# A change to a kernel

A Trainium2 kernel in raw Bass. Each change is traced through the code before it is run; then its result is given, and at the end why.

## The inputs

The reference program's inputs, by name, type and shape:

~~~text
x: float32 [12500, 16]
src: int32 [400000]
dst: int32 [400000]
edge_attr_8: float32 [400000, 8]
L1_gnn_node_enc_w0: float32 [16, 64]
L1_gnn_node_enc_b0: float32 [64]
L1_gnn_node_enc_w1: float32 [64, 64]
L1_gnn_node_enc_b1: float32 [64]
L1_gnn_node_enc_g: float32 [64]
L1_gnn_node_enc_beta: float32 [64]
L1_gnn_edge_enc_w0: float32 [8, 64]
L1_gnn_edge_enc_b0: float32 [64]
L1_gnn_edge_enc_w1: float32 [64, 64]
L1_gnn_edge_enc_b1: float32 [64]
L1_gnn_edge_enc_g: float32 [64]
L1_gnn_edge_enc_beta: float32 [64]
L1_gnn_edge_blk_w0: float32 [2, 192, 64]
L1_gnn_edge_blk_b0: float32 [2, 64]
L1_gnn_edge_blk_w1: float32 [2, 64, 64]
L1_gnn_edge_blk_b1: float32 [2, 64]
L1_gnn_edge_blk_g: float32 [2, 64]
L1_gnn_edge_blk_beta: float32 [2, 64]
L1_gnn_node_blk_w0: float32 [2, 128, 64]
L1_gnn_node_blk_b0: float32 [2, 64]
L1_gnn_node_blk_w1: float32 [2, 64, 64]
L1_gnn_node_blk_b1: float32 [2, 64]
L1_gnn_node_blk_g: float32 [2, 64]
L1_gnn_node_blk_beta: float32 [2, 64]
L1_gnn_dec_w0: float32 [64, 64]
L1_gnn_dec_b0: float32 [64]
L1_gnn_dec_w1: float32 [64, 16]
L1_gnn_dec_b1: float32 [16]
~~~

## The kernel

This version passes the check below. Parts that the changes do not touch are left out, as marked.

~~~python
from contextlib import ExitStack, contextmanager
from functools import partial
import concourse.bass as bass
from concourse import mybir
ALU = mybir.AluOpType
ACT = mybir.ActivationFunctionType
AX_X = mybir.AxisListType.X
F32 = mybir.dt.float32
BF16 = mybir.dt.bfloat16
F16 = mybir.dt.float16
I32 = mybir.dt.int32
U32 = mybir.dt.uint32
P = 128
N_NODES, N_EDGES, X_DIM, E_DIM, D, OUT_DIM, STEPS = 12500, 400000, 16, 8, 64, 16, 2
TILES = 4
CHUNK = TILES * P
ROUND = 2 * CHUNK
WIN = 64
# ... lines 19 to 28 left out
XROW = 64
XG = 32
# ... lines 31 to 34 left out
QUAD = 4
# ... lines 36 to 51 left out
PER = 7
# ... lines 53 to 73 left out
class Slot:
    def __init__(self, m, b):
        self.m, self.b = m, b
    def back(self, k):
        q = self.b - k
        return Slot(self.m + q // QUAD, q % QUAD)
    def exists(self):
        return not isinstance(self.m, int) or self.m >= 0
# ... lines 82 to 85 left out
    def half(self):
        return self.b % 2
def wait(eng, sem, slot, per=1):
    if slot.exists():
        eng.wait_ge(sem, slot.n * per + per)
def landed(eng, sems, slot, per=16):
    if slot.exists():
        eng.wait_ge(sems[slot.b], slot.m * per + per)
def held(eng, passed):
    eng.sem_inc(passed, 1)
# ... lines 96 to 137 left out
def gnn_kernel(nc, x, src, dst, edge_attr, w, out):
    with ExitStack() as ctx:
        def sb(name, shape, dt=F32):
            return ctx.enter_context(nc.sbuf_tensor(name, shape, dt))
# ... lines 142 to 161 left out
        ident = sb("ident", [P, P])
# ... lines 163 to 240 left out
        with ExitStack() as c1:
# ... lines 242 to 263 left out
            red = c1.enter_context(nc.sbuf_tensor("red_x", [P, P], F32))
# ... lines 265 to 275 left out
            with nc.Block() as block:
# ... lines 277 to 296 left out
                def _(act):
# ... lines 298 to 310 left out
                    nc.scalar.activation(rinv[:, :], red[:, :], ACT.Sqrt, bias=eps_c[:, 0:1], scale=1.0 / X_DIM).then_inc(s_dev, 1)
# ... lines 312 to 380 left out
                def _(pe):
                    pe.wait_ge(s_far, 1)
                    nc.tensor.matmul(far_ps[0:1, 0:P], far[:, 0:1], ident[:, :], start=True, stop=True).then_inc(s_far_row, 1)
# ... lines 384 to 409 left out
def sort_by_window(nc, src, dst, edge_attr, src_d, dst_d, attr_d, base_d, count_sb, row_f, part_f, ident):
    with ExitStack() as ctx:
        def sb(name, shape, dt=F32):
            return ctx.enter_context(nc.sbuf_tensor("so_" + name, shape, dt))
        def ps(name):
            return ctx.enter_context(nc.psum_tensor("so_ps_" + name, [P, 512], F32))
# ... lines 416 to 423 left out
        before = sb("before", [P, P])
# ... lines 425 to 441 left out
        passed = sem("passed")
        attr_v = edge_attr.rearrange("(p t) c -> p t c", t=N_TILES)
        with nc.Block() as block:
# ... lines 445 to 496 left out
            def _(pe):
                sort = pe.value_load(count_sb[0:1, 0:1], min_val=0, max_val=1)
                with pe.If(sort > 0):
# ... lines 500 to 514 left out
                    for q in range(2):
                        nc.tensor.matmul(rank_ps[0:1, P * q:P * q + P], start[:, q:q + 1], ident[:, :], start=True, stop=True)
                    for half in range(2):
                        c = slice(MAX_ROUNDS * half, MAX_ROUNDS * half + MAX_ROUNDS)
                        for q in range(2):
                            ins = nc.tensor.matmul(base_ps[half][0:1, 0:MAX_ROUNDS], ones[:, 0:1], begun[q][:, c],
# ... lines 521 to 531 left out
            def _(dve):
                v = nc.vector
                sort = dve.value_load(count_sb[0:1, 0:1], min_val=0, max_val=1)
                with dve.If(sort > 0):
# ... lines 536 to 555 left out
                    step(v.tensor_scalar(size_i[:, :], size_i[:, :], CHUNK - 1, None, ALU.add))
# ... lines 557 to 564 left out
                    step(v.tensor_scalar(cursor[:, :], rank_ps[0:1, 0:W], float(CHUNK), None, ALU.mult))
                    for half in range(2):
                        step(v.tensor_scalar(base_f[:, MAX_ROUNDS * half:MAX_ROUNDS * half + MAX_ROUNDS],
                                             base_ps[half][0:1, 0:MAX_ROUNDS], float(WIN), float(-WIN), ALU.mult, ALU.add))
                    v.tensor_scalar(base[:, :], base_f[:, :], float(LAST_BASE), None, ALU.min).then_inc(based, 1)
                    def place(t, first):
                        if not first:
                            dve.wait_ge(curs_ok, t + 1)
                            for arrived in put:
                                dve.wait_ge(arrived, t * 16)
                                held(dve, passed)
# ... lines 576 to 580 left out
                        v.tensor_tensor(picked[:, :], onehot[:, :], rank_ps[:, 0:W], ALU.mult).then_inc(pos_step, 1)
                        dve.wait_ge(pos_step, t * 2 + 1)
                        v.tensor_reduce(pos_f[:, :], picked[:, :], AX_X, ALU.add).then_inc(pos_step, 1)
                        dve.wait_ge(pos_step, t * 2 + 2)
                        v.tensor_copy(pos[:, :], pos_f[:, :]).then_inc(pos_ok, 1)
                        v.tensor_tensor(cursor[:, :], cursor[:, :], more_ps[0:1, 0:W], ALU.add).then_inc(curs_ok, 1)
# ... lines 587 to 589 left out
def edge_lists(nc, src_d, dst_d, base_d, local_d, key_d, x_parts, digit_d, xh_d, xg_d, base_sb, deg, row_f, row_bf, part_f, ident, count_sb, agg, idx_all, loc_all,
               gr, g_in, edge_attr, attr_d, s_at, weight_parts):
    with ExitStack() as ctx:
        def sb(name, shape, dt=F32):
            return ctx.enter_context(nc.sbuf_tensor("el_" + name, shape, dt))
# ... lines 595 to 614 left out
        rs, left = sb("rs", [P, P]), sb("left", [P, P])
# ... lines 616 to 623 left out
        t_ps = ctx.enter_context(nc.psum_tensor("el_tps", [P, 512], F32))
# ... lines 625 to 630 left out
        passed, agg_zero = sem("passed"), sem("agg_zero")
# ... lines 632 to 641 left out
        with nc.Block() as block:
# ... lines 643 to 652 left out
            def _(sp):
                sp.dma_start(base_row[:, :], base_d.rearrange("(k c) -> k c", k=MAX_BLOCKS)).then_inc(base_in, 16)
                sp.dma_start(base_sb[0:1, :], base_d.rearrange("(a c) -> a c", a=1)).then_inc(base_in, 16)
                def rows(k):
                    at = bass.ds(k, 1)
                    if later(k):
                        for waited, value in ((rows_f, k), (srow_ok, k)):
                            sp.wait_ge(waited, value)
                            held(sp, passed)
# ... lines 662 to 665 left out
                def store(k):
                    at = bass.ds(k, 1)
                    sp.wait_ge(lists_ok, k + 1)
                    held(sp, passed)
# ... lines 670 to 677 left out
                def spread(r):
                    if r >= 3:
                        sp.wait_ge(hot_ok, r - 2)
                    sp.dma_start(hi_bc[r % 3][0:NHI, :], digit_d[r:r + 1, :].broadcast_to([NHI, ROUND])).then_inc(bc_in[r % 3], 16)
# ... lines 682 to 701 left out
                held(sp, passed)
                sp.wait_ge(rows_out, 32)
            @block.scalar
            def _(act):
                def body(k):
# ... lines 707 to 714 left out
                    nc.scalar.activation(local_f[:, :], drow[:, :], ACT.Identity, bias=minus_base[:, bass.ds(k, 1)]).then_inc(rows_f, 1)
# ... lines 716 to 718 left out
                    nc.scalar.activation(idx_all[:, bass.ds(k * P, P)], t_ps[:, 0:P], ACT.Copy)
                    nc.scalar.activation(loc_all[:, bass.ds(k * P, P)], t_ps[:, P:2 * P], ACT.Copy).then_inc(lists_ok, 1)
                act.wait_ge(base_turned, 1)
                nc.scalar.activation(minus_base[:, :], t_ps[:, 0:MAX_BLOCKS], ACT.Copy).then_inc(base_ok, 1)
# ... lines 723 to 739 left out
                nc.scalar.activation(agg[:, :], zero_col[:, 0:1].broadcast_to([P, NODES]), ACT.Copy).then_inc(agg_zero, 1)
                act.wait_ge(agg_zero, 1)
                act.wait_ge(most_ok, 1)
                nc.scalar.activation(rs[:, :], rs[:, :], ACT.Sqrt).then_inc(root_ok, 1)
# ... lines 744 to 753 left out
                for i in range(3):
                    for half in range(2):
                        if i:
                            act.wait_ge(part_left, 2 * i - 1 + half)
                        nc.scalar.activation(x_parts[:, i, 2 * half:2 * half + 2, :].rearrange("p c m -> p (c m)"),
                                             halves_of[half].rearrange("p c h d -> p (c h d)"), ACT.Copy).then_inc(part_cut, 1)
            @block.vector
            def _(dve):
# ... lines 762 to 768 left out
                v.tensor_scalar(base_f[:, :, :], base_row[:, :].rearrange("p (c t) -> p c t", t=1).broadcast_to([MAX_BLOCKS, C_BLOCK, TILES]),
                                float(LAST_BASE), -1.0, ALU.min, ALU.mult).then_inc(base_made, 1)
                v.tensor_scalar(base_sb[:, :], base_sb[:, :], LAST_BASE, None, ALU.min).then_inc(base_made, 1)
                def one_hot(to, of, n, a, b):
                    return v.tensor_tensor(to[:, 0:n * (b - a)].rearrange("p (t a b) -> p t a b", t=b - a, b=2),
                                           row_bf[:, 0:n].rearrange("p (t a b) -> p t a b", t=1, b=2).broadcast_to([P, b - a, n // 2, 2]),
                                           of[:, a:b, :].rearrange("p t (a b) -> p t a b", a=1).broadcast_to([P, b - a, n // 2, 2]), ALU.is_equal)
# ... lines 776 to 788 left out
                def body(k, odd):
# ... lines 790 to 799 left out
                    v.tensor_copy(lo_b[:, :, :], s_lo[:, :].rearrange("p (t b) -> p t b", b=1).broadcast_to([P, P, 2]))
                    v.tensor_copy(hi_b[:, :, :], s_hi[:, :].rearrange("p (t b) -> p t b", b=1).broadcast_to([P, P, 2])).then_inc(digits_ok, 1)
# ... lines 802 to 819 left out
                v.tensor_scalar(rs[:, :], deg[:, :], 1.0, None, ALU.max).then_inc(most_ok, 1)
                dve.wait_ge(root_ok, 1)
                v.reciprocal(rs[:, :], rs[:, :]).then_inc(inverse_ok, 1)
                dve.wait_ge(inverse_ok, 1)
                dve.wait_ge(hx_in, 16)
                for q in half_cols:
                    v.tensor_tensor(hx[0:NHI, q, :], hx[0:NHI, q, :], rs[0:NHI, q].rearrange("p (r j) -> p r j", j=1).broadcast_to(
                        [NHI, P // 2, X_DIM]), ALU.mult).then_inc(rows_ok, 1)
# ... lines 828 to 832 left out
                of = rs
# ... lines 834 to 845 left out
                def pick(r):
# ... lines 847 to 849 left out
                    for j in range(PER):
                        at, to = 8 * r + j, PER * r + ring_place(j)
                        ins = v.scalar_tensor_tensor(unsummed[:, r % 2, j, :], row_f[:, :], lo_e[:, at:at + 1],
                                                     z_ps[r % 2][:, j // TILES, P * (j % TILES):P * (j % TILES) + P], ALU.is_equal, ALU.mult,
                                                     accum_out=fac[:, to:to + 1])
                    ins.then_inc(picked_ok, 1)
                def rest_of_table(i, half):
                    dve.wait_ge(part_cut, 2 * i + half + 1)
                    left = halves_of[half].rearrange("p c h d -> p (c h d)")
                    v.tensor_tensor(left, left, x_parts[:, i, 2 * half:2 * half + 2, :].rearrange("p c m -> p (c m)"),
                                    ALU.subtract).then_inc(part_left, 1)
                def scale(k):
# ... lines 862 to 866 left out
                    v.tensor_tensor(rows, rows, fac[:, PER * first:PER * last].rearrange("p (r j) -> p r j", j=1).broadcast_to(
                        [P, PER * (last - first), X_DIM]), ALU.mult).then_inc(scaled, 1)
# ... lines 869 to 875 left out
                for r in range(EARLY):
# ... lines 877 to 881 left out
                    if r % per_block == 2 and r > per_block:
                        scale(r // per_block - 1)
                scale(LIST_BLOCKS - 1)
                dve.wait_ge(scaled, LIST_BLOCKS)
            @block.tensor
            def _(pe):
                pe.wait_ge(base_made, 1)
                nc.tensor.transpose(t_ps[:, 0:MAX_BLOCKS], base_f[:, :, :].rearrange("p c t -> p (c t)"),
                                    ident[0:MAX_BLOCKS, 0:MAX_BLOCKS]).then_inc(base_turned, 1)
                pe.wait_ge(zero_ok, 3)
                nc.tensor.matmul(d_ps[0:NHI, 0:P], zeros[:, 0:NHI], zeros[:, :], start=True, stop=False, skip_group_check=True)
                def body(k, odd):
# ... lines 894 to 899 left out
                    nc.tensor.transpose(t_ps[:, 0:P], srow_f[:, :], ident[:, :])
                    nc.tensor.transpose(t_ps[:, P:2 * P], local_f[:, :], ident[:, :]).then_inc(tr_done, 1)
# ... lines 902 to 935 left out
def norm_rows(nc, dve_step, act_step, h, t_in, sq, red, rinv, eps_c, n, var_ok=None):
    v = nc.vector
    bc = lambda a: a.rearrange("p (r j) -> p r j", j=1).broadcast_to([P, n, X_DIM])
    dve_step(v.tensor_reduce(red, t_in, AX_X, ALU.add))
    dve_step(v.tensor_scalar(red, red, 1.0 / X_DIM, None, ALU.mult))
    dve_step(v.tensor_tensor(h, t_in, bc(red), ALU.subtract))
    dve_step(v.tensor_tensor(sq, h, h, ALU.mult))
    ins = v.tensor_reduce(red, sq, AX_X, ALU.add)
# ... lines 944 to 947 left out
    act_step(lambda: nc.scalar.activation(rinv, red, ACT.Sqrt, bias=eps_c[:, 0:1], scale=1.0 / X_DIM))
    dve_step(v.reciprocal(rinv, rinv))
    dve_step(v.tensor_tensor(h, h, bc(rinv), ALU.mult))
# ... lines 951 to 955 left out
class NodeTiles:
    def __init__(self, nc, sem, n_ps, more_ps, buf, agg, vecs, ident, eps_c, one_bf, mlp, w_in, w_mid, b1, w_agg=None, proj=None, tables=None,
                 x=None, x2_d=None, was_d=None, new_d=None, dec=None):
        self.nc, self.n_ps, self.buf, self.agg, self.vecs, self.ident, self.eps_c, self.one_bf = (
            nc, n_ps, buf, agg, vecs, ident, eps_c, one_bf)
# ... lines 961 to 965 left out
        (self.in_ok, self.part_ok, self.part_in, self.din_ok, self.root_ok, self.var_ok, self.dev_ok, self.hn_ok, self.tin_ok, self.ht_ok,
         self.pre, self.h_ok, self.y_ok, self.red_ok, self.sd_ok, self.t_ok, self.turned, self.new_ok, self.o_ok, self.copied,
         self.last_copied, self.hpre, self.hd_ok, self.out_ok, self.dstep, self.hstep, self.y_in, self.sq_ok, self.r_ok) = (sem("n_" + k) for k in (
             "was_in", "part_ok", "part_turned", "din_ok", "root_ok", "var_ok", "dev_ok", "hn_ok", "tin_ok", "ht_ok",
             "pre", "h_ok", "y_ok", "red_ok", "sd_ok", "t_ok", "turned", "new_ok", "o_ok", "copied",
             "last_copied", "hpre", "hd_ok", "stores_out", "dve_step", "hn_step", "y_in", "sq_ok", "r_ok"))
    def col(self, what):
        c = vcol(self.mlp, what)
        return self.vecs[:, c:c + 1]
# ... lines 975 to 994 left out
    def act_dev(self, act, u):
        wait_u(act, self.var_ok, u)
        self.nc.scalar.activation(self.buf["dev"][:, :], self.buf["var"][:, :], ACT.Sqrt, bias=self.eps_c[:, 0:1],
                                  scale=1.0 / X_DIM).then_inc(self.dev_ok, 1)
    def act_silu(self, act, u):
        wait_u(act, self.pre, u)
        self.nc.scalar.activation(self.buf["h"][:, :], self.n_ps[:, :], ACT.Silu, bias=self.col("b0")).then_inc(self.h_ok, 1)
    def act_sd(self, act, u):
        wait_u(act, self.red_ok, u)
        self.nc.scalar.activation(self.buf["sd"][:, :], self.buf["red"][:, :], ACT.Sqrt, bias=self.eps_c[:, 0:1],
                                  scale=1.0 / D).then_inc(self.sd_ok, 1)
    def act_decode(self, act, u):
        wait_u(act, self.hpre, u)
        self.nc.scalar.activation(self.buf["hd"][:, :], self.n_ps[:, :], ACT.Silu,
                                  bias=self.vecs[:, DEC_B0:DEC_B0 + 1]).then_inc(self.hd_ok, 1)
# ... lines 1010 to 1026 left out
    def pe_part(self, pe, u):
# ... lines 1028 to 1030 left out
        for q in range(2):
            for i in range(TILES):
                k = XG * (TILES * q + i)
                ins = self.nc.tensor.matmul(self.n_ps[:, k:k + XG], self.buf["part"][r, q, P * i:P * i + P], self.ident[r, r],
                                            start=True, stop=True)
        ins.then_inc(self.part_in, 1)
    def pe_turn_in(self, pe, u):
        wait_u(pe, self.hn_ok, u)
        for i in range(TILES):
            ins = self.nc.tensor.transpose(self.n_ps[0:32, P * i:P * i + P],
                                           self.buf["hn"][:, i, :, :].rearrange("p q c -> p (q c)"), self.ident[:, :])
# ... lines 1042 to 1063 left out
    def pe_turn(self, pe, u):
        wait_u(pe, self.t_ok, u)
        for i in range(TILES):
            ins = self.nc.tensor.transpose(self.n_ps[:, P * i:P * i + P], self.buf["t"][:, i, :, :].rearrange("p q d -> p (q d)"),
                                           self.ident[:, :])
        ins.then_inc(self.turned, 1)
# ... lines 1070 to 1098 left out
    def dve_x(self, dve, u):
# ... lines 1100 to 1105 left out
        bc = lambda k: b[k][:, :].rearrange("p (r j) -> p r j", j=1).broadcast_to([P, 8, X_DIM])
        wait_u(dve, self.root_ok, u)
        step(v.reciprocal(b["rs"][:, :], b["dev"][:, :]))
        step(v.tensor_tensor(flat("xs"), self.n_ps[:, 0:8 * XG].rearrange("p (k c) -> p k c", c=XG)[:, :, 0:X_DIM], bc("rs"), ALU.mult))
        wait_u(dve, self.in_ok, u, 16 * self.n_in)
        step(v.tensor_tensor(flat("x2"), flat("xs"), flat("xin"), ALU.add))
        step(v.tensor_reduce(b["mean"][:, :], flat("x2"), AX_X, ALU.add))
        step(v.tensor_scalar(b["mean"][:, :], b["mean"][:, :], 1.0 / X_DIM, None, ALU.mult))
        step(v.tensor_tensor(flat("xh"), flat("x2"), bc("mean"), ALU.subtract))
        step(v.tensor_tensor(flat("xs"), flat("xh"), flat("xh"), ALU.mult))
        step(v.tensor_reduce(b["var"][:, :], flat("xs"), AX_X, ALU.add))
        dve.sem_inc(self.var_ok, 1)
    def dve_hn(self, dve, u):
        v, b, per = self.nc.vector, self.buf, 2
        wait_u(dve, self.dev_ok, u)
        v.reciprocal(b["rs"][:, :], b["dev"][:, :]).then_inc(self.hstep, 1)
        dve.wait_ge(self.hstep, u * per + 1)
        v.tensor_tensor(b["xh"][:, :, :, :].rearrange("p q i c -> p (q i) c"), b["xh"][:, :, :, :].rearrange("p q i c -> p (q i) c"),
                        b["rs"][:, :].rearrange("p (r j) -> p r j", j=1).broadcast_to([P, 8, X_DIM]), ALU.mult).then_inc(self.hstep, 1)
# ... lines 1125 to 1129 left out
    def dve_squares(self, dve, u):
# ... lines 1131 to 1135 left out
        v.tensor_tensor(b["sq"][:, :, :], y, y_sb, ALU.mult).then_inc(self.sq_ok, 1)
        wait_u(dve, self.sq_ok, u)
        v.tensor_reduce(b["red"][:, :], b["sq"][:, :, :], AX_X, ALU.add).then_inc(self.red_ok, 1)
    def dve_scaled(self, dve, u):
        v, b = self.nc.vector, self.buf
        wait_u(dve, self.sd_ok, u)
        v.reciprocal(b["rs"][:, :], b["sd"][:, :]).then_inc(self.r_ok, 1)
        wait_u(dve, self.r_ok, u)
        v.tensor_tensor(b["t"][:, :, :, :].rearrange("p i q d -> p (i q) d"), self.n_ps[:, :].rearrange("p (k d) -> p k d", d=D),
                        b["rs"][:, :].rearrange("p (k d) -> p k d", d=1).broadcast_to([P, 8, D]), ALU.mult).then_inc(self.t_ok, 1)
    def dve_new(self, dve, u):
        v, b = self.nc.vector, self.buf
        wait_u(dve, self.turned, u)
        if not self.first:
            dve.wait_ge(self.out_ok, u * (16 * self.n_out) + 16 * self.n_out)
        ins = v.tensor_scalar(b["new"][:, :], self.n_ps[:, :], self.col("g"), self.col("beta"), ALU.mult, ALU.add)
# ... lines 1152 to 1156 left out
        v.tensor_tensor(b["new"][:, :], b["new"][:, :], b["was"][:, :], ALU.add).then_inc(self.new_ok, 1)
# ... lines 1158 to 1161 left out
    def dve_result(self, dve, u):
        v, b = self.nc.vector, self.buf
        wait_u(dve, self.o_ok, u)
        for q in range(2):
            v.tensor_tensor(b["res"][:, q, :, :].rearrange("p i c -> p (i c)"), self.o_ps[q][:, 0:TILES * OUT_DIM],
                            b["x2"][:, q, :, :].rearrange("p i c -> p (i c)"), ALU.add).then_inc(self.copied, 1)
        wait_u(dve, self.copied, u, 2)
        flat = b["res"][:, :, :, :].rearrange("p q i c -> p (q i) c")
        v.tensor_tensor(flat, flat, self.dec[2][:, :].rearrange("p (a c) -> p a c", a=1).broadcast_to([P, 8, OUT_DIM]),
                        ALU.add).then_inc(self.last_copied, 1)
# ... lines 1172 to 1290 left out
            self.dve_copy(dve, u, 1)
def first_layer(nc, idx_all, loc_all, gr, g_in, take_ok, key_d, x_parts, part_f, buf, attr_d, xg_d, edge_d, base_sb, agg, enc_w0, w_mid, b1_parts, one_bf, sum_g, ident, row_f, vecs, eps_c, count_sb, raw, s_at, work):
    with ExitStack() as ctx:
        def sb(name, shape, dt=F32):
            return ctx.enter_context(nc.sbuf_tensor("fl_" + name, shape, dt))
        def many(k, name, shape, dt=F32):
            return [sb(f"{name}{i}", shape, dt) for i in range(k)]
        def ps(name):
            return ctx.enter_context(nc.psum_tensor("fl_" + name, [P, 512], F32))
# ... lines 1300 to 1306 stand in the diff
        h = many(2, "h", [P, CHUNK])
        sq = sb("sq", [P, 8, D])
        red, sd, rs = (sb(k, [P, 8]) for k in ("red", "sd", "rs"))
        idle = sb("idle", [P, 2 * QUAD])
        at_ps, agg_ps, t_ps, x_ps = ps("atps"), ps("aggps"), ps("tps"), ps("xps")
        keys = agg_ps[:, 2 * WIN:3 * WIN]
        low_key = many(QUAD, "low_key", [P, P], F16)
        low_hot = [buf["was"][:, KEYS // 2 * k:KEYS // 2 * k + KEYS // 2].bitcast(BF16) for k in range(2)]
        top_i, top_f = buf["hd"][:, 0:MAX_ROUNDS].bitcast(I32), buf["hd"][:, 0:MAX_ROUNDS]
# ... lines 1316 to 1318 left out
        y_ps = [ps("yps0"), ps("yps1")]
        nodes = NodeTiles(sem=sem, n_ps=n_ps, more_ps=None, **work)
        attr_in, e_out = ([sem(f"{k}{i}") for i in range(QUAD)] for k in ("attr_in", "e_out"))
        passed = sem("passed")
# ... lines 1323 to 1330 left out
        zeroed, turned_in, attr_ok, pre, h_ok, y_ok, sq_ok, red_ok, sd_ok, r_ok, t_ok, turned, e_ok, oh_ok, sum_ok, one_added, added = (
            sem(k) for k in ("zeroed", "turned_in", "attr_ok", "pre", "h_ok", "y_ok", "sq_ok", "red_ok", "sd_ok", "r_ok", "t_ok",
                             "turned", "e_ok", "oh_ok", "sum_ok", "one_added", "added"))
# ... lines 1334 to 1337 left out
        col = lambda what: vecs[:, vcol("edge_enc", what):vcol("edge_enc", what) + 1]
        with nc.Block() as block:
            @block.sync
            def _(sp):
                def store(n):
                    if n.exists():
                        wait(sp, e_ok, n)
                        sp.dma_start(edge_d[bass.ds(n.n, 1)].rearrange("a p c -> (a p) c"), e[n.b][:, :]).then_inc(e_out[n.b], 16)
                def body(n, i=None, j=None):
# ... lines 1347 to 1349 left out
                    sp.dma_start(low_key[n.b][:, :], key_v[bass.ds(n.n, 1), PER, :].broadcast_to([P, P])).then_inc(key_in[n.b], 16)
# ... lines 1351 to 1356 left out
                for k in range(4, 0, -1):
                    landed(sp, e_out, last.back(k))
                    held(sp, passed)
# ... lines 1360 to 1367 left out
            def _(pe):
                def second(n):
                    if not n.exists():
                        return
                    wait(pe, h_ok, n)
                    wait(pe, t_ok, n.back(2))
                    y = y_ps[n.half]
                    nc.tensor.matmul(y[:, :], one_bf[:, :], b1_parts[:, :], start=True, stop=False)
                    for i in range(TILES):
                        ins = nc.tensor.matmul(y[:, P * i:P * i + P], h[n.half][:, P * i:P * i + P], w_mid[:, :],
                                               start=False, stop=i == TILES - 1)
                    ins.then_inc(y_ok, 1)
                def encode(n):
                    if not n.exists():
# ... lines 1382 to 1384 left out
                    for i in range(TILES):
                        ins = nc.tensor.matmul(h_ps[:, P * i:P * i + P], enc_w0[:, i, :], attr_t[n.half][:, :],
                                               start=True, stop=True)
                    ins.then_inc(pre, 1)
                def turn_in(n):
                    wait(pe, attr_ok, n.back(1))
                    landed(pe, attr_in, n)
                    held(pe, passed)
                    nc.tensor.transpose(at_ps[0:64, 0:P], attr[n.b][:, :, :].rearrange("p j c -> p (j c)"),
                                        ident[:, :]).then_inc(turned_in, 1)
                def sums(n):
                    if not n.exists():
                        return
                    wait(pe, t_ok, n)
# ... lines 1399 to 1401 left out
                    for c in range(2):
                        to = agg_ps[0:XROW + XG, WIN * c:WIN * c + WIN]
                        for i in range(TILES):
                            ins = nc.tensor.matmul(to, gx[n.b][:, i, c, :], ohb[n.b][:, c * TILES + i, :],
                                                   start=i == 0, stop=i == TILES - 1)
                    ins.then_inc(sum_ok, 1)
                def look(n):
                    if not n.exists():
                        return
                    wait(pe, hot_ok, n)
                    wait(pe, x_ok, n.back(1))
                    for c in range(KEYS // P):
                        for k in range(3):
                            ins = nc.tensor.matmul(x_ps[:, 0:TOPS * X_DIM], low_hot[n.half][:, P * c:P * c + P], x_parts[:, k, c, :],
                                                   start=c == 0 and k == 0, stop=c == KEYS // P - 1 and k == 2)
                    ins.then_inc(looked, 1)
                def turn(n):
                    if not n.exists():
# ... lines 1420 to 1427 stand in the diff
                    second(n.back(2))
                    encode(n.back(1))
                    wait(pe, oh_ok, n.back(2))
                    sums(n.back(4))
                    turn(n.back(4))
                    look(n.back(2))
                    if i is not None:
                        nodes.pe_late(pe, i, j)
                    elif isinstance(n.m, int):
                        rest_of_weights(n)
                def rest_of_weights(n):
# ... lines 1439 to 1447 left out
                    c = vcol("edge_blk0", "beta")
# ... lines 1449 to 1451 left out
                nc.tensor.matmul(y_ps[0][:, 0:NVEC], mean_w[:, :], vecs[:, :], start=True, stop=True).then_inc(s_vm, 1)
                pe.wait_ge(s_diag, 1)
                k = VEC.index("edge_enc")
                nc.tensor.matmul(y_ps[1][:, 0:D], ones_d[:, :], diag[k][:, :], start=True, stop=True).then_inc(s_rows, 1)
# ... lines 1456 to 1462 left out
                    sums(last.back(k))
                    turn(last.back(k))
                    if k == 4:
                        second(last.back(1))
                    if k > 2:
                        look(last.back(k - 2))
                nodes_again(pe, lambda u, j: nodes.pe_whole(pe, u, j), count_sb)
            @block.scalar
            def _(act):
# ... lines 1472 to 1477 stand in the diff
                    wait(act, y_ok, n)
                    nc.scalar.activation(sq[:, :, :].rearrange("p k d -> p (k d)"), y_ps[n.half][:, :], ACT.Square).then_inc(sq_ok, 1)
                def root(n):
                    if not n.exists():
                        return
                    wait(act, red_ok, n)
                    nc.scalar.activation(sd[:, :], red[:, :], ACT.Sqrt, bias=eps_c[:, 0:1], scale=1.0 / D).then_inc(sd_ok, 1)
                def silu(n, i=None, j=None):
                    if not n.exists():
                        return
                    warm(ACT.Silu, n)
                    wait(act, pre, n)
                    wait(act, y_ok, n.back(2))
                    nc.scalar.activation(h[n.half][:, :], h_ps[:, :], ACT.Silu, bias=col("b0")).then_inc(h_ok, 1)
                    if i is not None:
                        nodes.act_late_silu(act, i, j)
                    warm(ACT.Sqrt, n)
# ... lines 1495 to 1500 stand in the diff
                            wait(act, added, n.back(BEHIND))
                        nodes.act_late(act, i, j)
                        nodes.act_late_dma(act, i, j)
                nodes.act_begin(act)
# ... lines 1505 to 1513 stand in the diff
                nodes.act_end(act, done)
                held(act, passed)
            @block.vector
            def _(dve):
                v = nc.vector
                def attr_copy(n):
                    wait(dve, turned_in, n)
                    wait(dve, pre, n.back(2))
                    v.tensor_copy(attr_t[n.half][0:64, :], at_ps[0:64, 0:P]).then_inc(attr_ok, 1)
                def one_hots(n):
                    if not n.exists():
                        return
                    v.tensor_tensor(ohb[n.b][:, :, :], keys[:, 0:WIN].rearrange("p (j w) -> p j w", j=1).broadcast_to([P, 8, WIN]),
                                    loc_all[:, bass.ds(n.n * 8, 8)].rearrange("p (j w) -> p j w", w=1).broadcast_to([P, 8, WIN]),
                                    ALU.is_equal).then_inc(oh_ok, 1)
                def squares(n):
                    if not n.exists():
                        return
                    wait(dve, sq_ok, n)
                    v.tensor_reduce(red[:, :], sq[:, :, :], AX_X, ALU.add).then_inc(red_ok, 1)
                def scaled(n):
                    if not n.exists():
                        return
# ... lines 1537 to 1546 stand in the diff
                    landed(dve, g_in, n, 16 * PER)
                    held(dve, passed)
                    v.tensor_copy(gx[n.b][:, :, :, D:D + X_DIM].rearrange("p i c d -> p (i c) d")[:, 0:PER, :],
                                  gr[:, bass.ds((n.m & (RING // QUAD - 1)) * QUAD + n.b, 1), :, :].rearrange(
                                      "p a j d -> p (a j) d")).then_inc(take_ok, 1)
                def hot(n):
                    if not n.exists():
                        return
                    landed(dve, key_in, n)
                    wait(dve, looked, n.back(2))
                    for c in range(KEYS // P):
                        ins = v.tensor_scalar(low_hot[n.half][:, P * c:P * c + P], low_key[n.b][:, :], part4[:, c:c + 1], None, ALU.is_equal)
                    ins.then_inc(hot_ok, 1)
                def select(n):
                    if not n.exists():
                        return
                    wait(dve, looked, n)
                    v.scalar_tensor_tensor(of_top[:, :, :], row_f[:, 0:TOPS].rearrange("p (h d) -> p h d", d=1).broadcast_to([P, TOPS, X_DIM]),
                                           top_f[:, bass.ds(n.n, 1)], x_ps[:, 0:TOPS * X_DIM].rearrange("p (h d) -> p h d", d=X_DIM),
                                           ALU.is_equal, ALU.mult).then_inc(of_top_ok, 1)
                    wait(dve, of_top_ok, n)
                    v.tensor_reduce(gx[n.b][:, TILES - 1, 1, D:D + X_DIM], of_top[:, :, :].rearrange("p h d -> p d h"), AX_X,
                                    ALU.add).then_inc(x_ok, 1)
                def add_sums(n):
                    if not n.exists():
                        return
                    at = [dve.value_load(base_sb[0:1, bass.ds(n.n * 2 + c, 1)], min_val=0, max_val=LAST_BASE) for c in range(2)]
                    wait(dve, sum_ok, n)
                    wait(dve, added, n.back(1))
                    for c, done in enumerate((one_added, added)):
                        a = agg[0:XROW + XG, bass.ds(at[c], WIN)]
                        of = agg_ps[0:XROW + XG, WIN * c:WIN * c + WIN]
# ... lines 1579 to 1598 stand in the diff
                        nodes.dve_late(dve, i, j)
                    elif isinstance(n.m, int):
                        rest_of_weights(n)
                k = [0]
                def step(ins):
                    k[0] += 1
                    ins.then_inc(s_c, 1)
                    dve.wait_ge(s_c, k[0])
                def centre(names):
                    cols = [VEC.index(name) for name in names]
                    for i, name in zip(cols, names):
                        step(v.tensor_reduce(wmean[:, i:i + 1], w1[name][:, :], AX_X, ALU.add))
                        step(v.tensor_scalar(wmean[:, i:i + 1], wmean[:, i:i + 1], -1.0 / D, None, ALU.mult))
                    for i, name in zip(cols, names):
                        for h in range(2):
                            q = slice(64 * h, 64 * h + 64)
                            step(v.tensor_scalar(w1[name][q, q], w1[name][q, q], wmean[q, i:i + 1], None, ALU.add))
                def centre_bias(names):
                    for name in names:
                        c = vcol(name, "b1")
                        step(v.tensor_tensor(vecs[:, c:c + 1], vecs[:, c:c + 1], vmean[:, c:c + 1], ALU.subtract))
                        step(v.tensor_scalar(diag[VEC.index(name)][:, :], ident[0:D, 0:D], vecs[0:D, c:c + 1], None, ALU.mult))
                def bias_parts(name, of):
                    m = VEC.index(name)
                    left, part, rest = of, part_bf[:, D * m:D * m + D], rest_b[:, D * m:D * m + D]
                    for r in range(3):
                        q = slice(32 * r, 32 * r + 1)
                        step(v.tensor_copy(part, left))
                        step(v.tensor_copy(all_b1[q, m, :, :], part[q, :].rearrange("p (j d) -> p j d", j=1).broadcast_to([1, 8, D])))
# ... lines 1628 to 1631 left out
                def rest_of_weights(n):
                    if n.n == 4:
                        centre(others)
                    elif n.n == 5:
                        centre_bias(others)
                        for s in range(STEPS):
                            step(v.memset(carry[s][:, :], 0.0))
                            step(v.tensor_copy(carry[s][:, 0:D], ident[0:D, 0:D]))
                        betas = [vecs[0:D, vcol(name, "beta"):vcol(name, "beta") + 1] for name in EDGE_MLPS]
                        deg_col = slice(DEG_ROW, DEG_ROW + 1)
                        step(v.tensor_tensor(carry[0][:, deg_col], betas[0], betas[1], ALU.add))
                        step(v.tensor_tensor(carry[1][:, deg_col], carry[0][:, deg_col], betas[2], ALU.add))
                        dve.sem_inc(s_diag, 1)
                    elif n.n == 7:
# ... lines 1646 to 1653 left out
                        step(v.tensor_tensor(vecs[:, c:c + 1], vecs[:, c:c + 1], n_ps[:, m:m + 1], ALU.add))
                for a in attr_t:
                    step(v.memset(a[:, :], 0.0))
                for b in range(QUAD):
                    step(v.memset(gx[b][:, :, :, D + X_DIM:], 0.0))
                    step(v.memset(gx[b][:, :, :, D + ONE_AT:D + ONE_AT + 1], 1.0))
                step(v.tensor_copy(keys[:, 0:WIN], row_f[:, 0:WIN]))
                for c in range(KEYS // P):
                    step(v.tensor_scalar(part4[:, c:c + 1], part_f[:, :], float(P * c), None, ALU.add))
# ... lines 1663 to 1671 left out
                step(v.tensor_copy(vmean[:, :], y_ps[0][:, 0:NVEC]))
# ... lines 1673 to 1677 left out
                dve.wait_ge(s_rows, 1)
                bias_parts("edge_enc", y_ps[1][:, 0:D])
                dve.sem_inc(prepared, 1)
                nodes.dve_begin(dve)
                last = rounds_and_nodes(dve, body, count_sb, 2)
                for k in (2, 1):
                    select(last.back(k + 1))
                    if k == 2:
                        hot(last.back(1))
# ... lines 1687 to 1700 stand in the diff
    with ExitStack() as ctx:
        tag = mlp + "_"
        def sb(name, shape, dt=F32):
            return ctx.enter_context(nc.sbuf_tensor(tag + name, shape, dt))
        def many(k, name, shape, dt=F32):
            return [sb(f"{name}{i}", shape, dt) for i in range(k)]
        def ps(name):
            return ctx.enter_context(nc.psum_tensor(tag + name, [P, 512], F32))
        sem = ctx.enter_context(semaphores(nc, tag))
        dlb = many(QUAD, "dlb", [P, CHUNK], BF16)
        win = many(QUAD, "win", [P, P])
        g = many(QUAD, "g", [P, TILES, P])
        e = many(QUAD, "e", [P, CHUNK])
        new = many(QUAD, "new", [P, CHUNK])
        t = many(QUAD, "t", [P, TILES, 2, D])
        ohb = many(QUAD, "ohb", [P, 8, WIN])
        oha = many(2, "oha", [P, CHUNK])
        h = many(2, "h", [P, CHUNK])
        sq = sb("sq", [P, 8, D])
        red, sd, rs = (sb(k, [P, 8]) for k in ("red", "sd", "rs"))
        idle = sb("idle", [P, 2 * QUAD])
        h_ps = [ps(f"hps{i}") for i in range(2)]
        y_ps = [ps(f"yps{i}") for i in range(2)]
        t_ps, agg_ps, keys, n_ps = ps("tps"), ps("aggps"), ps("keys"), ps("nps")
        nodes = NodeTiles(sem=sem, n_ps=n_ps, more_ps=t_ps, **work)
        dlb_in, win_in, g_in, e_in, e_out = (
            [sem(f"{k}{i}") for i in range(QUAD)] for k in ("dlb_in", "win_in", "g_in", "e_in", "e_out"))
        passed = sem("passed")
        zeroed, pre, h_ok, y_ok, sq_ok, red_ok, sd_ok, r_ok, t_ok, turned, new_ok, oha_ok, ohb_ok, sum_ok, one_added, added = (
            sem(k) for k in ("zeroed", "pre", "h_ok", "y_ok", "sq_ok", "red_ok", "sd_ok", "r_ok", "t_ok", "turned", "new_ok",
                             "oha_ok", "ohb_ok", "sum_ok", "one_added", "added"))
        local_v = local_d.rearrange("(r c e) -> r c e", e=CHUNK, c=2)
        col = lambda what: vecs[:, vcol(mlp, what):vcol(mlp, what) + 1]
        with nc.Block() as block:
            @block.sync
            def _(sp):
                def store(n):
                    if keep and n.exists():
                        wait(sp, new_ok, n)
                        sp.dma_start(edge_d[bass.ds(n.n, 1)].rearrange("a p c -> (a p) c"), new[n.b][:, :]).then_inc(e_out[n.b], 16)
                def operands(n):
                    if not n.exists():
# ... lines 1743 to 1745 left out
                    for c in range(2):
                        q = slice(64 * c, 64 * c + 64)
                        sp.dma_start(dlb[n.b][q, :], local_v[bass.ds(n.n, 1), c, :].broadcast_to([64, CHUNK])).then_inc(dlb_in[n.b], 16)
# ... lines 1749 to 1764 left out
                if keep:
                    for k in (4, 3, 2, 1):
                        landed(sp, e_out, last.back(k))
                        held(sp, passed)
# ... lines 1769 to 1781 left out
            def _(pe):
                def sums(n):
                    if not n.exists():
                        return
                    wait(pe, t_ok, n)
# ... lines 1787 to 1792 left out
                def turn(n):
                    if not (keep and n.exists()):
                        return
                    wait(pe, new_ok, n.back(1))
                    for i in range(TILES):
                        ins = nc.tensor.transpose(t_ps[:, P * i:P * i + P], t[n.b][:, i, :, :].rearrange("p c d -> p (c d)"),
                                                  ident[:, :])
                    ins.then_inc(turned, 1)
                def second(n):
                    if not n.exists():
                        return
                    wait(pe, h_ok, n)
                    wait(pe, t_ok, n.back(2))
                    y = y_ps[n.half]
                    nc.tensor.matmul(y[:, :], one_bf[:, :], b1_parts[:, :], start=True, stop=False)
                    for i in range(TILES):
                        ins = nc.tensor.matmul(y[:, P * i:P * i + P], h[n.half][:, P * i:P * i + P], w_mid[:, :],
                                               start=False, stop=i == TILES - 1)
                    ins.then_inc(y_ok, 1)
                def body(n, i=None, j=None):
# ... lines 1813 to 1817 left out
                    landed(pe, win_in, n, 32)
                    wait(pe, oha_ok, n)
                    nc.tensor.matmul(h_ps[n.half][:, :], win[n.b][:, :], oha[n.half][:, :], start=True, stop=False)
                    landed(pe, e_in, n)
                    nc.tensor.matmul(h_ps[n.half][:, :], w_in[:, :], e[n.b][:, :], start=False, stop=False)
                    landed(pe, g_in, n, 128)
                    for i in range(TILES):
                        ins = nc.tensor.matmul(h_ps[n.half][:, P * i:P * i + P], g[n.b][:, i, :], ident[:, :], start=False,
# ... lines 1826 to 1834 left out
            def _(act):
# ... lines 1836 to 1838 left out
                def square(n):
                    if not n.exists():
                        return
                    wait(act, y_ok, n)
                    nc.scalar.activation(sq[:, :, :].rearrange("p k d -> p (k d)"), y_ps[n.half][:, :], ACT.Square).then_inc(sq_ok, 1)
                def root(n):
                    if not n.exists():
                        return
                    wait(act, red_ok, n)
                    nc.scalar.activation(sd[:, :], red[:, :], ACT.Sqrt, bias=eps_c[:, 0:1], scale=1.0 / D).then_inc(sd_ok, 1)
                def silu(n, i=None, j=None):
# ... lines 1850 to 1852 left out
                    nc.scalar.activation(h[n.half][:, :], h_ps[n.half][:, :], ACT.Silu, bias=col("b0")).then_inc(h_ok, 1)
# ... lines 1854 to 1870 left out
                held(act, passed)
                done = nodes_again(act, lambda u, j: nodes.act_whole(act, u, j), count_sb)
                nodes.act_end(act, done)
                held(act, passed)
            @block.vector
            def _(dve):
                v = nc.vector
                def one_hots(n):
                    landed(dve, dlb_in, n, 32)
                    wait(dve, pre, n.back(2))
                    v.tensor_tensor(oha[n.half][:, :], dlb[n.b][:, :], keys[:, WIN:WIN + 1].broadcast_to([P, CHUNK]),
                                    ALU.is_equal).then_inc(oha_ok, 1)
                    v.tensor_tensor(ohb[n.b][:, :, :], keys[:, 0:WIN].rearrange("p (j w) -> p j w", j=1).broadcast_to([P, 8, WIN]),
                                    loc_all[:, bass.ds(n.n * 8, 8)].rearrange("p (j w) -> p j w", w=1).broadcast_to([P, 8, WIN]),
                                    ALU.is_equal).then_inc(ohb_ok, 1)
                def squares(n):
                    if not n.exists():
                        return
                    wait(dve, sq_ok, n)
                    v.tensor_reduce(red[:, :], sq[:, :, :], AX_X, ALU.add).then_inc(red_ok, 1)
                def scaled(n):
                    if not n.exists():
                        return
                    wait(dve, sd_ok, n)
                    v.reciprocal(rs[:, :], sd[:, :]).then_inc(r_ok, 1)
                    wait(dve, r_ok, n)
                    v.tensor_tensor(t[n.b][:, :, :, :].rearrange("p i c d -> p (i c) d"), y_ps[n.half][:, :].rearrange("p (k d) -> p k d", d=D),
                                    rs[:, :].rearrange("p (k d) -> p k d", d=1).broadcast_to([P, 8, D]), ALU.mult).then_inc(t_ok, 1)
                def add_sums(n):
                    if not n.exists():
# ... lines 1901 to 1904 left out
                    for c, done in enumerate((one_added, added)):
# ... lines 1906 to 1908 left out
                        v.scalar_tensor_tensor(a, agg_ps[D * c:D * c + D, 0:WIN], col("g")[D * c:D * c + D, :], a,
                                               ALU.mult, ALU.add).then_inc(done, 1)
                def finish(n):
                    if not (keep and n.exists()):
                        return
                    wait(dve, turned, n)
                    landed(dve, e_out, n.back(4))
                    v.scalar_tensor_tensor(new[n.b][:, :], t_ps[:, :], col("g"), e[n.b][:, :], ALU.mult, ALU.add).then_inc(new_ok, 1)
                def body(n, i=None, j=None):
                    one_hots(n)
                    squares(n.back(1))
                    add_sums(n.back(3))
                    finish(n.back(3))
# ... lines 1922 to 1933 left out
                finish(last.back(3))
                scaled(last.back(1))
                for k in (2, 1):
                    add_sums(last.back(k))
                    finish(last.back(k))
                nodes_again(dve, lambda u, j: nodes.dve_whole(dve, u, j), count_sb)
_W = ["node_enc", "edge_enc", "edge_blk", "node_blk"]
_WNAMES = [f"{k}_{p}" for k in _W for p in ("w0", "b0", "w1", "b1", "g", "beta")] + ["dec_w0", "dec_b0", "dec_w1", "dec_b1"]
# ... lines 1942 to 1956 left out
~~~

## The check

Each version is built for the chip and then run in the instruction-level simulator with its race detector on. The run must end, and the outputs must be finite and agree with the reference within bounds. A version can fail by a data race, a semaphore race, a deadlock, NaN or inf, wrong values, a read of memory that it has not written, or a refusal by the build. The simulator fills memory that was never written with NaN and refuses most reads of bytes that still belong to an earlier tile.

## Change 1, to the kernel above

~~~diff
--- before.py
+++ after.py
@@ -1300,7 +1300,6 @@
         sem = ctx.enter_context(semaphores(nc, "fl_"))
         attr = many(QUAD, "attr", [P, 8, E_DIM])
         gx = many(QUAD, "gx", [P, TILES, 2, D + XG])
-        t = many(QUAD, "t", [P, TILES, 2, D])
         ohb = many(QUAD, "ohb", [P, 8, WIN])
         e = many(QUAD, "e", [P, CHUNK])
         attr_t = many(2, "attr_t", [P, P])
@@ -1420,8 +1419,7 @@
                         return
                     wait(pe, e_ok, n.back(1))
                     for i in range(TILES):
-                        ins = nc.tensor.transpose(t_ps[:, P * i:P * i + P], t[n.b][:, i, :, :].rearrange("p c d -> p (c d)"),
-                                                  ident[:, :])
+                        ins = nc.tensor.transpose(t_ps[:, P * i:P * i + P], gx[n.b][:, i, :, 0:D], ident[:, :])
                     ins.then_inc(turned, 1)
                 def body(n, i=None, j=None):
                     turn_in(n)
@@ -1472,6 +1470,13 @@
                 def warm(func, n):
                     k = 2 * n.b + (0 if func == ACT.Silu else 1)
                     nc.scalar.activation(idle[:, k:k + 1], eps_c[:, :], func)
+                def finish(n):
+                    if not n.exists():
+                        return
+                    wait(act, turned, n)
+                    landed(act, e_out, n.back(4))
+                    held(act, passed)
+                    nc.scalar.activation(e[n.b][:, :], t_ps[:, :], ACT.Identity, bias=col("beta"), scale=col("g")).then_inc(e_ok, 1)
                 def square(n):
                     if not n.exists():
                         return
@@ -1495,6 +1500,7 @@
                 def body(n, i=None, j=None):
                     square(n.back(2))
                     silu(n.back(1), i, j)
+                    finish(n.back(4))
                     root(n.back(2))
                     if i is not None:
                         if i == BEHIND:
@@ -1505,9 +1511,13 @@
                 last = rounds_and_nodes(act, body, count_sb, 2)
                 square(last.back(2))
                 silu(last.back(1))
+                finish(last.back(4))
                 root(last.back(2))
                 square(last.back(1))
+                finish(last.back(3))
                 root(last.back(1))
+                finish(last.back(2))
+                finish(last.back(1))
                 wait(act, added, last.back(1))
                 held(act, passed)
                 done = nodes_again(act, lambda u, j: nodes.act_whole(act, u, j), count_sb)
@@ -1537,10 +1547,8 @@
                     wait(dve, sd_ok, n)
                     v.reciprocal(rs[:, :], sd[:, :]).then_inc(r_ok, 1)
                     wait(dve, r_ok, n)
-                    for to in (t[n.b][:, :, :, :], gx[n.b][:, :, :, 0:D]):
-                        ins = v.tensor_tensor(to.rearrange("p i c d -> p (i c) d"), y_ps[n.half][:, :].rearrange("p (k d) -> p k d", d=D),
-                                              rs[:, :].rearrange("p (k d) -> p k d", d=1).broadcast_to([P, 8, D]), ALU.mult)
-                    ins.then_inc(t_ok, 1)
+                    v.tensor_tensor(gx[n.b][:, :, :, 0:D].rearrange("p i c d -> p (i c) d"), y_ps[n.half][:, :].rearrange("p (k d) -> p k d", d=D),
+                                    rs[:, :].rearrange("p (k d) -> p k d", d=1).broadcast_to([P, 8, D]), ALU.mult).then_inc(t_ok, 1)
                 def take(n):
                     if not n.exists():
                         return
@@ -1579,20 +1587,13 @@
                         if c:
                             wait(dve, one_added, n)
                         v.scalar_tensor_tensor(a, of, sum_g[:, 0:1], a, ALU.mult, ALU.add).then_inc(done, 1)
-                def finish(n):
-                    if not n.exists():
-                        return
-                    wait(dve, turned, n)
-                    landed(dve, e_out, n.back(4))
-                    v.tensor_scalar(e[n.b][:, :], t_ps[:, :], col("g"), col("beta"), ALU.mult, ALU.add).then_inc(e_ok, 1)
                 def body(n, i=None, j=None):
+                    one_hots(n.back(2))
                     select(n.back(3))
                     attr_copy(n)
-                    one_hots(n.back(2))
                     hot(n.back(1))
                     squares(n.back(2))
                     add_sums(n.back(4))
-                    finish(n.back(4))
                     take(n.back(3))
                     scaled(n.back(2))
                     if i is not None:
@@ -1687,14 +1688,12 @@
                     one_hots(last.back(k))
                     squares(last.back(k))
                     add_sums(last.back(k + 2))
-                    finish(last.back(k + 2))
                     take(last.back(k + 1))
                     scaled(last.back(k))
                 select(last.back(1))
                 take(last.back(1))
                 for k in (2, 1):
                     add_sums(last.back(k))
-                    finish(last.back(k))
                 nodes_again(dve, lambda u, j: nodes.dve_whole(dve, u, j), count_sb)
 def edge_step(nc, idx_all, loc_all, local_d, edge_d, ps_d, pr_d, base_sb, agg, w_in, w_mid, b1_parts, one_bf, ident, row_f, part64,
               vecs, eps_c, mlp, keep, count_sb, work):
~~~

### Trace

1. Hunks in order.
 - Allocation: the four `t` buffers [P, 4, 2, 64] F32 of `first_layer` go, 2 KiB per partition each. SBUF use falls.
 - `turn` on the tensor queue: reads `gx[n.b][:, i, :, 0:D]`, a [128, 2, 64] view with inner stride D + XG = 96, into `t_ps`.
 - Scalar queue: gains `finish(n)`, which waits `turned` and `e_out`, reads `t_ps`, writes `e[n.b]` and increments `e_ok`. It sits after `silu` and before `root` in `body`, and four calls go into the drain.
 - `scaled`: one write, to `gx` only, carrying `t_ok`.
 - Vector queue: `finish` is removed from body and drain, and `one_hots(n.back(2))` moves to the front.

2. Legality of the moved evacuation. `nc.scalar.activation(e[n.b][:, :], t_ps[:, :], ACT.Identity, bias=col("beta"), scale=col("g"))` computes g·x + beta, what the removed `tensor_scalar` with mult then add computed. ScalarE may read PSUM, 512 fp32 fill one bank, the output is SBUF, and the two [P, 1] operands are a documented form. The `edge_enc` columns arrive in `vecs`, passed into the function; `silu` already reads one there as `col("b0")`. The later vector writes to `vecs` that are printed hit `b1` columns and `edge_blk1` b0, not `edge_enc` g or beta. Same values, legal operands.

3. Transposing a strided view. Does `gx[n.b][:, i, :, 0:D]` give the same rows as `t`? The partition dim stays dim 0; the free dims are [96, 2] and [1, 64], so 128 columns in order c, d, as the old `"p c d -> p (c d)"` had them. An element in slot i, c starts at (2i + c)·96, and 63 is the largest d, so columns D and up (gathered x, the one, the zeros) are not read. The input is fp32 and the output fp32. The Trainium skill's SBUF page says later dims are element steps along the partition, which this obeys. Whether the builder insists on a flattened two-dim input is not shown; the printed code has no such check, and this remains the residual doubt on the build.

4. Who writes those bytes before `turn`? `scaled(n)` writes `gx[n.b][..., 0:D]` and increments `t_ok`. In the tensor body, `sums(n.back(4))` runs `wait(pe, t_ok, n)` and `turn(n.back(4))` follows on that queue. For n = 4, `sums(0)` needs t_ok ≥ 1, given by the vector's body 2. Data present.

5. Can `gx` be overwritten while `turn` still reads it? In vector body n, `scaled(n-2)` overwrites the slot of n-6. Body 6 writes round 4 into slot 0, held by round 0. Before that, body 6 runs `add_sums(2)`, which waits sum_ok ≥ 3. On the tensor queue the order is sums(0), turn(0), sums(1), turn(1), sums(2). `turn(1)` waits e_ok ≥ 1, and the scalar gives that only after `wait(act, turned, 0)`. So sum 2 is semaphore-ordered after turn 0 completed, not merely issued. At n = 100: `scaled(98)` replaces round 94; add_sums(96) has passed; turn(95), ahead of sums(96), waited for e_ok of 94. Drain: `scaled(last-1)` replaces last-5; `add_sums(last-3)` precedes it, and turn(last-4) waited for e_ok of last-5. The removed `turned` wait is replaced by this chain. The matrix columns written by `take` and `select` are disjoint from the read ones, and `sums` of the older round is earlier still.

6. `t_ps` as a bank. The tensor engine writes it in `turn(n)` after `wait(pe, e_ok, n.back(1))`; the scalar reads it after `turned`. With n = 1, turn(1) needs e_ok ≥ 1, which fires on completion of the read of round 0. ScalarE and TensorE are never in it together. The vector no longer touches it in the printed rounds, and `nodes` gets `more_ps=None`. No collision.

7. `e` and its store. `store` waits `e_ok` for n and then issues the DMA; `finish(n)` waits `e_out` of n-4 before writing. For n = 4: slot 0, wait 16. The next increment of that semaphore comes from the store of round 4, which follows this `e_ok`. The added `held` increments `passed`, already incremented by several queues, with no printed wait on it. No ambiguous count arises.

8. `one_hots` first. Its `keys` live in the `agg_ps` bank, columns 128 to 191. Body n runs one_hots(n-2); does the tensor engine write that bank then? sums(n-5) was waited in body n-1 by add_sums(n-5). sums(n-4) comes after `wait(pe, oh_ok, n.back(2))`, met only by this very one_hots. Its target `ohb[(n-2).b]` was last read by sums(n-6), already complete. So the move is ordered at both ends. It frees the tensor queue earlier.

9. Cycle test in the body. Scalar: square(n-2), silu(n-1), finish(n-4), root(n-2). finish(n-4) needs tensor turn(n-4), which needs oh_ok(n-2) (first in vector body n), t_ok(n-4) (vector body n-2) and e_ok(n-5) (scalar body n-1). None of these needs root(n-2). Vector scaled(n-2) needs root(n-2), so it is after turn(n-4), and turn does not wait for it. Tensor look(n-2) needs x_ok(n-3), from select(n-3), which needs looked(n-3) of the previous body. `nodes.pe_late` comes after turn, and root already followed `act_late_silu`, so the new wait adds no edge back. Part of the node waits is left out.

10. Cycle test in the drain. Scalar finish(last-4) needs turn(last-4), whose e_ok(last-5) came from the last body. square(last-1) needs `second(last.back(1))`, called after turn at k = 4, with t_ok(last-3) already given. finish(last-3) needs turn(last-3): e_ok(last-4) is done, and oh_ok(last-1) comes after scaled(last-2), which needs root(last-2), placed before finish(last-3). root(last-1) then releases scaled(last-1). finish(last-2) and finish(last-1) follow turns that need t_ok(last-2), t_ok(last-1) and earlier e_ok. The unprinted waits in the tensor drain are not judged. Each round is finished exactly once: last-4 to last-1.

11. Small shared buffers. `sd` is rewritten by root(n-2) after red_ok(n-2), which the vector issues after its r_ok wait of n-3, so the earlier reciprocal has read it. `sq` is rewritten after root(n-3) saw red_ok(n-3). `y_ps` is reused after t_ok(n-2), now on the single product that reads it. Nothing now depends on the removed product.

12. Weighing. No printed line reads the removed `t`, and every moved access has an order. The riskiest is the reuse of `gx` under `turn`, closed by `wait(pe, e_ok, n.back(1))` ahead of the next `sums` together with the vector's sum_ok wait. The remaining doubts are a builder rule on the strided transpose and the lines left out. The forecast is a pass.

Verdict before the run: it passes the check (chance of passing: 84 in 100).

### Result

The version was refused by the build.

~~~text
AssertionError: matmul: the stationary operand (lhsT) lowers to [[768, 128], [96, 2], [1, 64]], which must be a [K, M] pattern with exactly one free dimension (got 3 dims including the partition dim); slice or rearrange lhsT so its free dims merge (the compiler back end: "RHS AP can only have one free dimension")
  line 1455, in _: last = rounds_and_nodes(pe, body, count_sb, 2)
  line 118, in rounds_and_nodes: body(Slot(m, b))
  line 1430, in body: turn(n.back(4))
  line 1422, in turn: ins = nc.tensor.transpose(t_ps[:, P * i:P * i + P], gx[n.b][:, i, :, 0:D], ident[:, :])
~~~

## Trying a fix

The message refuses the transpose in `turn` (line 1422), reached through `turn(n.back(4))`. A transpose takes its data as the stationary operand, lhsT, which may have one free dimension. `gx` is [P, TILES, 2, D + XG]: with D = 64 and XG = 32, one partition holds 4·2·96 = 768 elements, the step of [768, 128]. Across c, `[:, i, :, 0:D]` gives [96, 2] and [1, 64]; since 96 is not 64, they cannot merge. The removed `t` had step 64, so its two dims merged into 128. The new transpose line set this off; step 3 left the rule as a doubt. The repair must supply one dimension per transpose and keep the output rows. Closing the gap in `gx` would break `sums`, whose stationary slice needs all 96 columns together. Splitting by c in `turn` keeps `t` removed. The other printed transposes read dense views.

~~~diff
--- before.py
+++ after.py
@@ -1420,5 +1420,6 @@
                     wait(pe, e_ok, n.back(1))
                     for i in range(TILES):
-                        ins = nc.tensor.transpose(t_ps[:, P * i:P * i + P], gx[n.b][:, i, :, 0:D], ident[:, :])
+                        for c in range(2):
+                            ins = nc.tensor.transpose(t_ps[D * c:D * c + D, P * i:P * i + P], gx[n.b][:, i, c, 0:D], ident[:, :])
                     ins.then_inc(turned, 1)
                 def body(n, i=None, j=None):
~~~

Each stationary operand becomes [768, 128], [1, 64]. Its 64 output rows start at partition 0 or 64, exactly where the 128-column transpose put c = 0 and c = 1. Each round issues eight transposes, the last alone raising `turned`, so the counts stand. Nothing accumulates in `t_ps`. New risks are the output start at partition 64 and a fault in the moved `finish` or left-out drain waits that the refusal hid; the traced orders make both modest. Chance of passing: 86 in 100.

The patched version was refused by the build.

~~~text
DOES NOT COMPILE: (Matmult: I-16033)Source Kernel "kernel:"File "kernel.py",line 1423 [INTERNAL_ERROR] [NCC_IBIR151] PSUM partition on transpose matrix multiplication outputs must be 0, got partition 64 instead!
[cut]
~~~

### A second try, on top of the first

The first fault is gone: the stationary slices were accepted. The patch fell short, because its split brought in a second rule. The message, which is cut, points at line 1423, the patched transpose, and says that a transpose's PSUM output must start at partition 0, not 64. For c = 1 the output `t_ps[D * c:D * c + D, ...]` starts at D·1 = 64; c = 0 starts at 0. `finish` reads all 128 rows as c then d, so the second half has to stay there. The repair can therefore put those rows at 64 by an operation outside the transpose rule. A plain matmul computes lhsT.T @ rhs, so the same slice against `ident` gives its transpose; `pe_part` turns its data in that way. Each matmul writes separate bytes with `start=True, stop=True`, so none accumulates onto another.

~~~diff
--- before.py
+++ after.py
@@ -1421,5 +1421,6 @@
                     for i in range(TILES):
                         for c in range(2):
-                            ins = nc.tensor.transpose(t_ps[D * c:D * c + D, P * i:P * i + P], gx[n.b][:, i, c, 0:D], ident[:, :])
+                            ins = nc.tensor.matmul(t_ps[D * c:D * c + D, P * i:P * i + P], gx[n.b][:, i, c, 0:D], ident[:, :],
+                                                   start=True, stop=True)
                     ins.then_inc(turned, 1)
                 def body(n, i=None, j=None):
~~~

The output rule named transposes, and partition 64 is a 32-aligned column tile for an ordinary matmul; the vector's read of `agg_ps[D * c:D * c + D, 0:WIN]` in `edge_step` makes such an output likely there too. All `gx` rows read are written by `scaled`, so multiplying by zeros adds nothing unless one is not finite. Eight matmuls fill the bank and the last raises `turned`. Slight rounding and a hidden ordering fault remain the risks. Chance of passing: 86 in 100.

The patched version passed the check.

The run confirms that the build accepts both halves as plain matmuls and that the values and orders pass; the patched version was not run on a chip. The patch cures the fault and keeps `t` removed. It gives up one 128-column transpose per `i` for two matmuls. The scalar `finish` and the moved `one_hots` were run only together, so the pass does not judge either alone. The last forecast inferred an output at partition 64 in `edge_step` from the vector's printed read; the lines that write those rows are left out.

## Why change 1 failed

One rule refused the change, and a second refused the first patch, each stated by its message: a stationary operand has exactly one free dimension, and a transpose's PSUM output starts at partition 0. The dense `t[n.b][:, i, :, :].rearrange("p c d -> p (c d)")` met both before the change: its dims merged, and one transpose filled all output rows from partition 0. A plain matmul against `ident` is not under the second rule.

On a chip. The build refuses this version, so no program exists and nothing reaches a chip.

The trace in hindsight. Step 3 went wrong. It computed the right shape, "the free dims are [96, 2] and [1, 64]", and then closed the operand with "The Trainium skill's SBUF page says later dims are element steps along the partition, which this obeys." That rule settles which bytes are addressed, not how many free dims the stationary operand may have. It left the builder's rule as a residual doubt, without testing whether the two dims could merge. Step 1 misnamed a step: its "inner stride D + XG = 96" is the step of the outer free dim, and the innermost step is 1.

The code gave a hint: printed transposes of multi-dim tiles flatten them first, as in `rearrange("p c d -> p (c d)")`, `"p j c -> p (j c)"` and `"p q d -> p (q d)"`. The new slice came without that flattening. Step 12 named the strided transpose as a remaining doubt but ranked the reuse of `gx` above it.

The address in step 3 is right. For the split by `c`, the code gave a second hint: `pe_part` turns its data with `matmul` against `self.ident[r, r]`, the form that the patched version uses for both halves.

To carry over. When a transpose or the stationary operand of a matmul is moved to a slice of a wider tile, check that its free dims merge into one: here the outer step, 96, had to equal the inner count, 64. If the operand is split instead, check where each output starts: an fp32 transpose's, as here, must be at PSUM partition 0, while a plain matmul against the identity was accepted at 64.
